# A change to a kernel

A Trainium2 kernel in raw Bass. Each change is traced through the code before it is run; then its result is given, and at the end why.

## The inputs

From the reference program:

~~~python
kernel_name = 'mk_xattn_ffn_d1_seqx_r2_e8bc42'
~~~

The reference program's inputs, by name, type and shape:

~~~text
x: float32 [4, 1024, 512]
ctx_1024: float32 [4, 1024, 512]
mask_BxS2_bf1: bool [4, 1024]
L0_ffn_wqkv: float32 [2, 512, 1536]
L0_ffn_q_scale: float32 [2, 64]
L0_ffn_k_scale: float32 [2, 64]
L0_ffn_wo: float32 [2, 512, 512]
L0_ffn_ln_g: float32 [2, 512]
L0_ffn_ln_b: float32 [2, 512]
L0_ffn_w1: float32 [2, 512, 2730]
L0_ffn_b1: float32 [2, 2730]
L0_ffn_w2: float32 [2, 1365, 512]
L0_ffn_b2: float32 [2, 512]
~~~

## The kernel

This version passes the check below. Parts that the changes do not touch are left out, as marked.

~~~python
import itertools
import numpy as np
import concourse.bass as bass
from concourse import mybir
from concourse.alu_op_type import AluOpType as ALU
F32 = mybir.dt.float32
F32R = mybir.dt.float32r
U8 = mybir.dt.uint8
ACT = mybir.ActivationFunctionType
AX = mybir.AxisListType.X
P = 128
BATCH, SEQ, DIM = 4, 1024, 512
TPB = SEQ // P
TILES = BATCH * TPB
HALF = DIM // 2
KC = DIM // P
HEADS, HD = 8, 64
QKV = 3 * HEADS * HD
HID = int(DIM * 4 * 2 / 3)
DEPTH = 2
HC = (HID + P - 1) // P
FULL = HC - 1
GROUP = 4
GROUPS = TILES // GROUP
# ... lines 25 to 30 left out
BAND_SCALE = float(np.float32(1.0) / np.sqrt(np.float32(DIM)))
WIN = 3 * P
# ... lines 33 to 38 stand in the diff
EARLY_BYTES = 37376
ATTEND_FIRST_BYTES = 20992
OUT_BYTES = 8192
def hid_rows(j):
    return min(P, HID - j * P)
# ... lines 44 to 54 left out
    def wait_ge(self, sem, value):
        if value > self.passed.get(id(sem), 0):
            self.passed[id(sem)] = value
            self.engine.wait_ge(sem, value)
class Plan:
    def __init__(self, nc, start):
        self.nc, self.at = nc, start
    def tensor(self, name, shape, dtype=F32):
        size = int(np.prod(shape[1:])) * (1 if dtype == U8 else 4)
        t = self.nc.alloc_sbuf_tensor_at(name, shape, dtype, offset=self.at)
        self.at += (size + 31) // 32 * 32
        return t
    def ring(self, name, n, shape, dtype=F32, tail=""):
        return [self.tensor(f"{name}{i}{tail}", shape, dtype) for i in range(n)]
    def pair(self, name, shape):
        at = self.at
        t = self.tensor(name, shape, F32R)
        raw = self.nc.alloc_sbuf_tensor_at(name + "_raw", shape, F32, offset=at)
# ... lines 73 to 77 left out
def window(t):
    k = t % TPB
    lo, hi = max(k - 1, 0), min(k + 1, TPB - 1)
# ... lines 81 to 85 left out
def lap(n, ring, by=16):
    return by * (n // ring + 1)
PAIRS = HEADS // 2
LATE_PAIRS = (2, 3)
PARTS = (2, 0, 1)
PROJECTED = ((0, 6, 12), (12, 17, 22), (22, 25, 29), (29, 32, 36))
def sums_at(s):
# ... lines 93 to 98 stand in the diff
    S = Sems(nc)
    fixed = Plan(nc, FREE_BASE)
    ident = fixed.tensor("ident", [P, P])
    half_power = fixed.tensor("half_power", [P, 16])
    stats = fixed.tensor("stats", [P, 2, 32])
# ... lines 104 to 106 left out
    bank_pair = nc.alloc_psum_tensor("bank_pair", [P, 2, 512], F32)[:, :, :]
    turned_pair = nc.alloc_psum_tensor("turned_pair", [P, 2, 512], F32)[:, :, :]
# ... lines 109 to 114 stand in the diff
    wqkv_h, wqkv_raw = plan.pair("wqkv_h", [P, KC, QKV])
    wqkv_l = plan.tensor("wqkv_l", [P, KC, QKV], F32R)
    at_wo = plan.at
    wo_h, wo_raw = plan.pair("wo_h", [P, KC, DIM])
# ... lines 119 to 124 left out
    def attend_weight(part):
        if part == "wo":
            return wo_h[:, :, :], wo_l[:, :, :], wo_raw[:, :, :]
        cols = slice(part * DIM, (part + 1) * DIM)
        return wqkv_h[:, :, cols], wqkv_l[:, :, cols], wqkv_raw[:, :, cols]
    B = Mem()
    plan = Plan(nc, at_late)
# ... lines 132 to 141 left out
    plan = Plan(nc, at_early)
# ... lines 143 to 159 left out
    B.moments = plan.tensor("moments", [P, 8, 16])
    assert plan.at <= SBUF_END
    attends, ffns = [], []
    for l in range(DEPTH):
        A, sfx = Mem(), f"_{l}"
        plan = Plan(nc, at_late)
        A.kT = plan.tensor("kT" + sfx, [P, 2, PAIRS, SEQ], F32R)
        A.v_rows = plan.tensor("v_rows" + sfx, [P, TPB, HEADS * HD])
        A.qT = plan.ring("qT", 2, [P, 2, DIM], F32R, sfx)
        A.far = plan.tensor("far" + sfx, [P, WIN])
        A.score = plan.ring("lscore", 4, [P, WIN], F32, sfx)
        A.prob = plan.ring("lprob", 2, [P, 2, WIN], F32, sfx)
        A.probT = plan.ring("lprobT", 2, [P, 2, WIN], F32, sfx)
        A.oT = plan.tensor("oT" + sfx, [P, 2, DIM], F32R)
        assert plan.at <= at_gain
        plan = Plan(nc, at_early)
        A.rope_cos = plan.tensor("rope_cos" + sfx, [P, TPB, 2 * HD])
        A.rope_sin = plan.tensor("rope_sin" + sfx, [P, TPB, 2 * HD])
        A.scales = plan.tensor("scales" + sfx, [P, 2 * HD])
        A.h_in = plan.ring("s_in", 2, [P, DIM], F32, sfx)
        A.hT = plan.ring("hT", 2, [P, 2, DIM], F32R, sfx)
        assert plan.at == at_early + ATTEND_FIRST_BYTES <= at_early + 2 * BLOCK_BYTES
        A.square = plan.tensor("square" + sfx, [P, 2, DIM])
        A.with_cos = plan.tensor("with_cos" + sfx, [P, 2, DIM])
        A.with_sin = plan.tensor("with_sin" + sfx, [P, 2, DIM])
        A.turned_qk = plan.tensor("turned_qk" + sfx, [P, 2, DIM])
        assert plan.at <= at_out
        plan = Plan(nc, at_out)
        A.res_in = plan.ring("s_res", 2, [P, DIM], F32, sfx)
        A.s_out = plan.ring("a_out", 2, [P, DIM], F32, sfx)
        assert plan.at <= at_top
        attends.append(A)
        Fm, sfx = Mem(), f"_f{l}"
        Fm.block_h, Fm.block_raw, Fm.block_l = ([None] * HC for _ in range(3))
# ... lines 194 to 197 left out
        plan = Plan(nc, phase_base)
# ... lines 199 to 201 left out
        Fm.h_in = plan.ring("h_in", 2, [P, DIM], F32, sfx)
        Fm.h_norm = plan.ring("h_norm", 2, [P, DIM], F32, sfx)
        assert plan.at <= at_wo
        plan = Plan(nc, at_wo)
        place_block(plan, 5)
        uT_behind_block = plan.tensor("uT2" + sfx, [P, 2, GROUP * P], F32R)
        assert plan.at <= at_late
        plan = Plan(nc, at_late)
        for j in range(6, HC):
            place_block(plan, j)
        Fm.hT = [hT_even, plan.tensor("fhT1" + sfx, [P, 2, KC, GROUP * P], F32R)]
        Fm.bias2 = plan.tensor("bias2" + sfx, [P, DIM])
        Fm.uT = plan.ring("uT", 1, [P, 2, GROUP * P], F32R, sfx)
        assert plan.at <= at_gain
        plan = Plan(nc, at_gain)
        Fm.gain = plan.tensor("gain" + sfx, [P, DIM])
        Fm.shift = plan.tensor("shift" + sfx, [P, DIM])
        assert plan.at <= at_early
        plan = Plan(nc, at_early)
        place_block(plan, 3)
        place_block(plan, 4)
        Fm.u = plan.ring("u", 2, [P, GROUP * P], F32, sfx)
        Fm.uT.append(plan.tensor("uT1" + sfx, [P, 2, GROUP * P], F32R))
        Fm.uT.append(uT_behind_block)
        Fm.gate = plan.ring("gate", 2, [P, GROUP * P], F32, sfx)
        assert plan.at <= at_out
        plan = Plan(nc, at_out)
        Fm.res = plan.ring("res", 3, [P, DIM], F32, sfx)
        Fm.x1_in = plan.tensor("x1_in" + sfx, [P, DIM]) if l == DEPTH - 1 else None
        assert plan.at <= at_top
        plan = Plan(nc, phase_base)
        Fm.res_last = plan.tensor("res_last" + sfx, [P, DIM])
        Fm.x1_last = plan.tensor("x1_last" + sfx, [P, DIM])
        plan = Plan(nc, at_top)
        place_block(plan, 0)
        Fm.bias1 = plan.tensor("bias1" + sfx, [P, 2, HC])
        assert plan.at <= SBUF_END
        ffns.append(Fm)
    def w1_part(block, j, half, c):
        n = hid_rows(j)
        at = (half * KC + c) * n
        return block[:, at:at + n]
    def w2_part(block, j):
        n = hid_rows(j)
        return block[0:n, 2 * KC * n:2 * KC * n + DIM]
    def block_piece(l, piece):
# ... lines 248 to 250 left out
        if piece == FULL:
            return [b[:, 0:2 * KC * hid_rows(FULL)] for b in three]
        return [w2_part(b, FULL) for b in three]
# ... lines 254 to 262 stand in the diff
    heads16 = lambda s: s.rearrange("p a (h d) -> p (a h) d", d=HD)
# ... lines 264 to 268 left out
    def sync_program(e):
        w = Waits(e)
        def load(to, source, sem):
            e.dma_start(to, source).then_inc(sem, 16)
        def load_attend_weights(l):
            if l:
                w.wait_ge(S("down"), GROUP * ((l * GROUPS - 1) * HC + 3))
            wq = wqkv[l].rearrange("(c p) n -> p c n", p=P)
            for order, part in enumerate(PARTS):
                cols = slice(part * DIM, (part + 1) * DIM)
# ... lines 279 to 284 left out
        def wait_stored(l, feed, t):
            for i in (t, t - 1) if t else (t,):
                n = l * TILES + i
                if feed == "ffn":
                    w.wait_ge(S("a_store", n % 2), lap(n, 2))
                elif l:
                    w.wait_ge(S("f_store", (n - TILES) % 3), lap(n - TILES, 3))
                else:
                    w.wait_ge(S("s_store", i % 2), lap(i, 2))
        def load_shifted(to, src, t, sem):
            b, r = rows(t)
            load(to[:, 0:HALF], stream[src][b, 1 + r:1 + r + P, 0:HALF], sem)
            load(to[:, HALF:], stream[src][b, r:r + P, HALF:], sem)
# ... lines 298 to 364 left out
        def attend(l):
# ... lines 366 to 374 left out
            if l:
                w.wait_ge(S("down"), GROUP * GROUPS * HC * l)
                w.wait_ge(S("f_out"), base)
                for i in range(3):
                    w.wait_ge(S("f_store", i), lap(base - 1 - (base - 1 - i) % 3, 3))
            else:
                w.wait_ge(S("mix"), TILES)
                w.wait_ge(S("x1"), TILES)
            load(A.far[:, :], consts["far"], S("far_in"))
            w.wait_ge(S("ln_normed"), base)
            load(ffns[l].gain[:, :], ln_g[l].partition_broadcast(P), S("gain_in"))
            load(ffns[l].shift[:, :], ln_b[l].partition_broadcast(P), S("gain_in"))
            for s in range(TILES + 3):
                t, tail = s - 2, s - 3
                if 0 <= t < TILES:
# ... lines 390 to 399 stand in the diff
                            w.wait_ge(S("s_normed"), TILES)
                            for k in (0, 1):
                                w.wait_ge(S("x1_store", k), lap(TILES - 2 + k, 2))
                                w.wait_ge(S("s_store", k), lap(TILES - 2 + k, 2))
                        load_block(l, 0)
# ... lines 405 to 416 stand in the diff
                        load_block(l, 4)
        def load_block(l, j):
            n, raw = hid_rows(j), ffns[l].block_raw[j]
# ... lines 420 to 425 left out
        def load_bias1(l):
            bias1 = ffns[l].bias1
            for half in (0, 1):
                v = b1[l, half * HID:(half + 1) * HID]
                load(bias1[:, half, 0:FULL], v[0:FULL * P].rearrange("(j p) -> p j", p=P), S("bias1_in"))
                load(bias1[0:hid_rows(FULL), half, FULL:HC], v[FULL * P:HID].unsqueeze(1), S("bias1_in"))
# ... lines 432 to 437 stand in the diff
            Fm, base = ffns[l], l * TILES
            def load_last_residual():
                b, r = rows(TILES - 1)
                w.wait_ge(S("up"), (l * GROUPS + GROUPS - 1) * HC)
                load(Fm.res_last[:, :], stream[2 * l + 1][b, 1 + r:1 + r + P, :], S("last_in"))
                load(Fm.x1_last[:, :], x1_dram[b, r:r + P, :], S("last_in"))
            def load_residual(t):
                n, (b, r) = base + t, rows(t)
                if n >= 3:
                    w.wait_ge(S("f_store", n % 3), lap(n - 3, 3))
# ... lines 448 to 491 left out
    def tensor_program(e):
        w = Waits(e)
        def transposes(bank, source, n, done):
            for i in range(n):
                ins = e.transpose(bank[:, i * P:(i + 1) * P], source[:, i * P:(i + 1) * P], ident[:, :])
            ins.then_inc(done, 1)
# ... lines 498 to 529 left out
        def band_scores(t):
            lo, hi, n, _ = window(t)
# ... lines 532 to 538 left out
            for c in range(KC):
                ins = products(bank[:, 0:n], [B.queryT[t % 2][:, i, c * P:(c + 1) * P] for i in (0, 1)],
                               (B.keyT_h[:, c, keys], B.keyT_l[:, c, keys]), False, c == KC - 1)
            ins.then_inc(S("scores"), 1)
        def band_total(t):
# ... lines 544 to 548 left out
            e.matmul(bank_pair[:, 0, :], B.ones[:, :], B.ctx_sum[:, :], start=True, stop=True).then_inc(S("total"), 1)
        def turn_first_rows(l):
            n = l * TILES
            w.wait_ge(S("s_in", n % 2), lap(n, 2, 32))
            if l:
# ... lines 554 to 560 stand in the diff
            for at in range(first, last):
                part, (c, i) = PARTS[at // 12], divmod(at % 12, 3)
                bank = banks[0] if part == 2 else bank_pair[:, part, :]
                if (c, i) == (0, 0):
                    w.wait_ge(S("hT_low"), n + 1)
                    w.wait_ge(S("attend_weight_high"), 4 * l + at // 12 + 1)
                    if part == 2:
                        w.wait_ge(S("v_rows"), n)
                        w.wait_ge(S("a_out"), base + max(0, t - 3))
                        if t == 0:
                            w.wait_ge(S("f_out") if l else S("keyT_low"), base - 3 if l else TILES)
                    else:
                        w.wait_ge(S("with_sin"), 2 * n - 1 + part)
# ... lines 574 to 576 left out
                cols = slice(part * DIM, (part + 1) * DIM)
                ins = e.matmul(bank, A.hT[n % 2][:, i % 2, c * P:(c + 1) * P], (wqkv_l if i == 2 else wqkv_h)[:, c, cols],
# ... lines 579 to 600 left out
        def attend(l):
            A, base = attends[l], l * TILES
            def turn_h(t):
# ... lines 604 to 614 stand in the diff
                w.wait_ge(S("hT_low"), base + min(t + 3, TILES))
# ... lines 616 to 625 left out
            def scores(t, p):
                n = base + t
                _, _, cols, first = reach(t)
# ... lines 629 to 633 left out
                for q_part, k_part in ((0, 0), (1, 0), (0, 1)):
                    for i, half in enumerate(half_of):
                        u = 8 * n + 2 * p + i
                        w.wait_ge(S("lmax"), u - 1)
                        ins = e.matmul(banks[2 + i][:, 0:cols], A.qT[n % 2][half, q_part, p * P:(p + 1) * P],
# ... lines 639 to 659 left out
            def wait_misc(t, p):
                if p == 1:
                    w.wait_ge(S("hT_low"), base + min(t + 4, TILES))
# ... lines 663 to 666 left out
            def mix(t, p):
                n = base + t
                k, tiles, _, _ = reach(t)
                wait_copied(n, p)
# ... lines 671 to 677 stand in the diff
                        ins = e.matmul(banks[5][half, p * P:(p + 1) * P],
                                       A.v_rows[:, k - tiles + 1 + j, h * HD:(h + 1) * HD],
                                       A.probT[(PAIRS * n + p) % 2][:, i, j * P:(j + 1) * P], start=j == 0, stop=j == tiles - 1)
                ins.then_inc(S("lmix"), 1)
            def project_out(t, half):
                n = base + t
                if half == 0:
                    w.wait_ge(S("oT_low"), n + 1)
# ... lines 686 to 693 stand in the diff
                if half:
                    ins.then_inc(S("wo_done"), 1)
            for s in range(TILES + 3):
                t, tail = s - 2, s - 3
                live, ended = 0 <= t < TILES, 0 <= tail < TILES
                for p in range(PAIRS):
# ... lines 700 to 711 left out
                    if p == 2 and 1 <= s <= TILES:
# ... lines 713 to 742 stand in the diff
            w.wait_ge(S("fhT_low"), n)
            w.wait_ge(S("oT_low"), (l + 1) * TILES)
# ... lines 745 to 751 stand in the diff
            bank = up_bank(m)
            w.wait_ge(S("fhT_low"), base + GROUP * (g + 1))
            wait_block(l, j)
            if 2 <= m < 4:
                w.wait_ge(S("lmax"), HEADS * (base + TILES))
            elif m == 4:
# ... lines 758 to 769 stand in the diff
                n, q = hid_rows(j), step + g * HC + j
                uT = Fm.uT[q % 3]
                w.wait_ge(S("uT_low"), q + 1)
                wait_block(l, j)
                for i in range(GROUP):
                    if j == 0:
                        if g:
                            w.wait_ge(S("f_out"), base + (g - 1) * GROUP + i + 1)
                        else:
                            w.wait_ge(S("a_out"), base + TILES)
                            w.wait_ge(S("lprobT"), PAIRS * (base + TILES))
# ... lines 781 to 786 stand in the diff
                        continue
                    for order in (0, 1):
                        up(l, g, j, order)
# ... lines 790 to 801 left out
    def scalar_program(e):
        w = Waits(e)
        def copy(to, source):
            return e.activation(to, source, ACT.Copy)
        def attend_split_begin(l, order):
            _, low, raw = attend_weight((PARTS + ("wo",))[order])
            w.wait_ge(S("wqkv_in", order), 16 * (l + 1))
            copy(low, raw).then_inc(S("attend_weight_round"), 1)
        def attend_split_finish(l, order):
            high, _, raw = attend_weight((PARTS + ("wo",))[order])
            w.wait_ge(S("attend_weight_low"), 4 * l + order + 1)
            copy(high, raw).then_inc(S("attend_weight_high"), 1)
        def ffn_split_begin(l, j):
            for piece in split_pieces(j):
                _, low, raw = block_piece(l, piece)
                w.wait_ge(S("w_in", j), 48 * (l + 1))
                copy(low, raw).then_inc(S("ffn_weight_round"), 1)
        def ffn_split_finish(l, j):
            for piece in split_pieces(j):
                high, _, raw = block_piece(l, piece)
                w.wait_ge(S("ffn_weight_low"), (HC + 1) * l + piece + 1)
                copy(high, raw).then_inc(S("ffn_weight_high"), 1)
# ... lines 824 to 846 left out
        def normalise(to, source, st):
            return e.activation(to, source, ACT.Identity, bias=st[:, 14:15], scale=st[:, 15:16])
# ... lines 849 to 862 left out
        def band_normalise_query(t):
            w.wait_ge(S("x_offset"), t + 1)
            w.wait_ge(S("x_turned"), t - 1)
            normalise(B.xn[t % 2][:, :], B.x_in[t % 7][:, :], B.moments[:, t % 4, :]).then_inc(S("xn_normed"), 1)
        def split_h(l, t):
            A, n = attends[l], l * TILES + t
            w.wait_ge(S("h_turned"), n + 1)
# ... lines 870 to 876 stand in the diff
            w.wait_ge(S("masked_diag"), 1)
            for s in range(TILES + 7):
                if 0 <= s - WEIGHTS_AT - 3 < 8:
                    order, finish = divmod(s - WEIGHTS_AT - 3, 2)
# ... lines 881 to 900 left out
        def attend(l):
            A, base = attends[l], l * TILES
            def wait_phase():
                if l:
                    w.wait_ge(S("down"), GROUP * GROUPS * HC * l)
                    w.wait_ge(S("f_out"), base)
                else:
                    w.wait_ge(S("mix"), TILES)
                    w.wait_ge(S("x1"), TILES)
            def square(t):
                n = base + t
                w.wait_ge(S("qk_projected"), n + 1)
# ... lines 913 to 918 stand in the diff
                u = 8 * n + h
# ... lines 920 to 923 left out
            def split_q(t):
# ... lines 925 to 927 left out
                copy(A.qT[n % 2][:, 0, :], turned_bank[1]).then_inc(S("qT_high"), 1)
            def split_k(t):
                n, cols = base + t, slice(t % TPB * P, (t % TPB + 1) * P)
# ... lines 931 to 955 left out
            for s in range(TILES + 3):
                t, tail = s - 2, s - 3
                live, ended = 0 <= t < TILES, 0 <= tail < TILES
                for p in range(PAIRS):
# ... lines 960 to 975 left out
                    if p == 2 and 1 <= s <= TILES:
# ... lines 977 to 997 stand in the diff
            if g >= 2:
# ... lines 999 to 1024 stand in the diff
                        split_normalised(l, (g + 1) * GROUP + (j - 3) // 2, banks[5])
                    if l + 1 < DEPTH and g == GROUPS - 1 and 5 <= j:
                        order, finish = divmod(j - 5, 2)
# ... lines 1028 to 1035 left out
    def vector_program(e):
        w = Waits(e)
        settled = itertools.count(1)
        def settle(ins):
            ins.then_inc(S("vector_settled"), 1)
# ... lines 1041 to 1055 stand in the diff
        def band_query_statistics(t):
            w.wait_ge(S("x_in", t % 7), lap(t, 7))
            band_moments(B.x_in[t % 7][:, :], B.moments[:, t % 4, :], "x", t)
# ... lines 1059 to 1071 left out
        def band_add_x(t):
            sm, x1 = B.soft[:, t % 8, :], B.x1_out[t % 2]
# ... lines 1074 to 1090 left out
        def band_turn_ctx(t):
            cols = slice(t % TPB * P, (t % TPB + 1) * P)
            w.wait_ge(S("keyT_high"), t + 1)
            low(B.keyT_l[:, :, cols], banks[0].rearrange("p (c n) -> p c n", c=KC), B.keyT_h[:, :, cols], S("keyT_low"))
        def band_exponents(t):
# ... lines 1096 to 1099 left out
            e.tensor_tensor_reduce(B.score[:, 0:n], banks[2 + t % 2][:, 0:n], B.outside[:, off:off + n], -BAND_SCALE, -MASKED,
                                   ALU.add, ALU.min, B.soft[:, t % 8, 0:1]).then_inc(S("score_max"), 1)
        def split_first_rows(l):
# ... lines 1103 to 1109 stand in the diff
                    band_query_statistics(s - 1)
                if 0 <= s - 4 < TILES:
# ... lines 1112 to 1128 left out
        def attend(l):
            A, base = attends[l], l * TILES
            def split_h(t):
# ... lines 1132 to 1138 stand in the diff
                inverse = sm[:, 16 + 2 * p:18 + 2 * p]
                w.wait_ge(S("lprob"), 8 * n + 2 * p + 2)
                e.reciprocal(inverse, sm[:, 8 + 2 * p:10 + 2 * p]).then_inc(S("rden"), 1)
                w.wait_ge(S("rden"), PAIRS * n + p + 1)
                if p in LATE_PAIRS:
                    ins = e.tensor_scalar(prob[:, 1, 0:cols], prob[:, 1, 0:cols], inverse[:, 1:2], None, ALU.mult)
                else:
                    ins = e.tensor_tensor(prob[:, :, 0:cols], prob[:, :, 0:cols],
                                          inverse.unsqueeze(2).to_broadcast([P, 2, cols]), ALU.mult)
                ins.then_inc(S("pscaled"), 1)
            def maximum(t, h):
                n, cols, sm = base + t, reach(t)[2], small[:, (base + t) % 2, :]
# ... lines 1151 to 1161 left out
            def split_k(t):
                n, cols = base + t, slice(t % TPB * P, (t % TPB + 1) * P)
# ... lines 1164 to 1168 left out
                e.tensor_reduce(norm[:, n % 2, 0:16], heads16(A.square[:, :, :]), AX, ALU.add).then_inc(S("norm_sum"), 1)
# ... lines 1170 to 1181 left out
            def add_residual(t):
                n = base + t
                w.wait_ge(S("wo_done"), n + 1)
                w.wait_ge(S("s_res", n % 2), lap(n, 2))
                if n >= 2:
                    w.wait_ge(S("a_store", n % 2), lap(n - 2, 2))
                e.tensor_tensor(A.s_out[n % 2][:, :], banks[0], A.res_in[n % 2][:, :], ALU.add).then_inc(S("a_out"), 1)
            for s in range(TILES + 3):
                t, tail = s - 2, s - 3
                live, ended = 0 <= t < TILES, 0 <= tail < TILES
                for p in range(PAIRS):
# ... lines 1193 to 1195 left out
                    if ended and p == 1:
                        split_out(tail)
# ... lines 1198 to 1203 stand in the diff
                        norm_sum(s - 1)
                    if p == 1 and s + 1 < TILES:
                        split_h(s + 1)
                    if p == 2 and 1 <= s <= TILES:
                        split_q(s - 1)
                    if ended and p == 3:
# ... lines 1210 to 1233 stand in the diff
            Fm, n = ffns[l], l * TILES + t
            st, h = stats[:, t % 2, :], Fm.h_norm[n % 2][:, :]
            w.wait_ge(S("ln_moments"), n + 1)
            w.wait_ge(S("fh_turned"), n - 1)
            w.wait_ge(S("gain_in"), 32 * (l + 1))
            settle(e.scalar_tensor_tensor(out=h, in0=Fm.h_in[n % 2][:, :], scalar=st[:, 12:13], in1=Fm.gain[:, :],
                                          op0=ALU.subtract, op1=ALU.mult))
            w.wait_ge(S("ln_rstd"), n + 1)
            e.scalar_tensor_tensor(out=h, in0=h, scalar=st[:, 15:16], in1=Fm.shift[:, :], op0=ALU.mult,
                                   op1=ALU.add).then_inc(S("ln_normed"), 1)
        def split_normalised(l, t, bank):
            n, (g, i) = l * TILES + t, divmod(t, GROUP)
# ... lines 1246 to 1263 stand in the diff
                    res = (Fm.res_last if is_last(l, g * GROUP + i) else Fm.res[n % 3])[:, :]
                    w.wait_ge(S("res_x1") if l == DEPTH - 1 else S("res_bias"), g * GROUP + i + 1 if l == DEPTH - 1 else n + 1)
                    w.wait_ge(S("down"), GROUP * (step + g * HC + FULL) + i + 1)
# ... lines 1267 to 1273 stand in the diff
                        finish_group(g - 1)
                    if g + 1 < GROUPS and j in (1, 3, 5, 7):
                        moments(l, (g + 1) * GROUP + j // 2)
# ... lines 1277 to 1288 left out
    def pool_program(e):
        w = Waits(e)
        settled = itertools.count(1)
        def settle(ins):
            ins.then_inc(S("pool_settled"), 1)
            w.wait_ge(S("pool_settled"), next(settled))
# ... lines 1295 to 1342 left out
        def attend(l):
# ... lines 1344 to 1386 left out
            for s in range(TILES + 3):
                t = s - 2
                live, projected = 0 <= t < TILES, 1 <= s <= TILES
                for p in range(PAIRS):
# ... lines 1391 to 1395 left out
                        divide(t, p)
# ... lines 1397 to 1404 stand in the diff
            Fm, base = ffns[l], l * TILES
            def residual(t):
# ... lines 1407 to 1410 left out
                else:
                    w.wait_ge(S("res_in", n % 3), lap(n, 3))
                w.wait_ge(S("bias2_in"), 16 * (l + 1))
                e.tensor_tensor(res, res, Fm.bias2[:, :], ALU.add).then_inc(S("res_bias"), 1)
# ... lines 1415 to 1448 left out
    base = (half_idx + f(0.4 * HD)) / f(1.4 * HD)
# ... lines 1450 to 1472 left out
        return nc.dram_tensor(name, a.shape, mybir.dt.from_np(a.dtype), kind="ExternalInput").ap()
# ... lines 1474 to 1479 left out
~~~

## The check

Each version is built for the chip and then run in the instruction-level simulator with its race detector on. The run must end, and the outputs must be finite and agree with the reference within bounds. A version can fail by a data race, a semaphore race, a deadlock, NaN or inf, wrong values, a read of memory that it has not written, or a refusal by the build. The simulator fills memory that was never written with NaN and refuses most reads of bytes that still belong to an earlier tile.

## Change 1, to the kernel above

~~~diff
--- before.py
+++ after.py
@@ -33,6 +33,7 @@
 FREE_BASE = 16512
 SUM_AHEAD = 4
 WEIGHTS_AT = 5
+NORMALISE_AT = 12
 SBUF_END = 229344
 BLOCK_BYTES = 2 * (2 * KC * P + DIM) * 4
 LATE_BYTES = 87040
@@ -93,6 +94,9 @@
     if s > 4:
         return (s + SUM_AHEAD - 1,) if s + SUM_AHEAD - 1 < TILES else ()
     return (2 * s - 2, 2 * s - 1) if s > 0 else ()
+def early_tile(s):
+    i, odd = divmod(s - NORMALISE_AT, 2)
+    return i if 0 <= i < GROUP and not odd else None
 def split_pieces(j):
     return (10, 11) if j == FULL else (j,)
 def build(nc, x, ctx, mask, wqkv, q_scale, k_scale, wo, ln_g, ln_b, w1, b1, w2, b2, consts, out):
@@ -109,6 +113,7 @@
     turned_bank = (turned_pair[:, 0, :], turned_pair[:, 1, :])
     banks = [nc.alloc_psum_tensor(f"bank{i}", [P, 512], F32)[:, :] for i in (0, 2, 3, 5)]
     banks = [banks[0], turned_bank[1], banks[1], banks[2], turned_bank[0], banks[3]]
+    early_dram = [nc.dram_tensor(f"early{l}", [GROUP * P, DIM], F32).ap() for l in range(DEPTH)]
     x1_dram = nc.dram_tensor("x1_dram", [BATCH, SEQ, DIM], F32).ap()
     stream = [nc.dram_tensor(f"stream{i}", [BATCH, SEQ + 1, DIM], F32).ap() for i in range(2 * DEPTH)]
     plan = Plan(nc, phase_base)
@@ -254,9 +259,13 @@
     def up_bank(m):
         return bank_pair[:, m, :] if m < 2 else banks[2 + (m + 1) % 3]
     def early_bank(t):
-        return (bank_pair[:, 0, :], bank_pair[:, 1, :], banks[0], bank_pair[:, 0, :])[t]
-    def first_rows_bank(l):
-        return banks[5] if l else turned_bank[1]
+        return (banks[0], bank_pair[:, 0, :], bank_pair[:, 0, :], bank_pair[:, 1, :])[t]
+    def early_rows(l, t):
+        return (ffns[l].h_in + ffns[l].h_norm)[t]
+    def rows_bank(l, t):
+        return banks[5] if l and t < 2 else turned_bank[1]
+    def h_in_lap(l, t):
+        return 32 * (l * (TILES - GROUP) // 2 + (t - GROUP) // 2 + 1)
     def is_last(l, t):
         return l == DEPTH - 1 and t == TILES - 1
     y_banks = [banks[0], bank_pair[:, 0, :], bank_pair[:, 1, :], banks[1]]
@@ -390,10 +399,17 @@
                     load_residual(t)
                 if s + 2 < TILES:
                     attend_load(l, s + 2)
+                i = early_tile(s)
+                if i is not None:
+                    w.wait_ge(S("norm_sum"), base + s)
+                    wait_stored(l, "ffn", i)
+                    load_shifted(A.square[:, 0, :], 2 * l + 1, i, S("early_in"))
+                    w.wait_ge(S("ln_normed"), base + i + 1)
+                    load(early_dram[l][i * P:(i + 1) * P, :], A.square[:, 1, :], S("early_store"))
                 for p in range(PAIRS):
                     if 0 <= tail < TILES and p == PAIRS - 1:
                         store(tail)
-                    if (s, p) == (TILES - 1, 0):
+                    if (s, p) == (TILES - 6, 0):
                         if l:
                             w.wait_ge(S("down"), GROUP * GROUPS * HC * l)
                         else:
@@ -405,12 +421,11 @@
                         load_bias1(l)
                     if (s, p) == (TILES, 0):
                         w.wait_ge(S("qk_projected"), base + TILES)
-                        ffn_load(l, 0)
-                        ffn_load(l, 1)
+                        w.wait_ge(S("early_store"), 16 * GROUP * (l + 1))
+                        for i in range(GROUP):
+                            load(early_rows(l, i)[:, :], early_dram[l][i * P:(i + 1) * P, :], S("early_again"))
                         load_block(l, 1)
                         load_block(l, 2)
-                    if s == TILES and p >= 2:
-                        ffn_load(l, p)
                     if (s, p) == (TILES + 1, 0):
                         w.wait_ge(S("k_turned"), base + TILES)
                         load_block(l, 3)
@@ -432,6 +447,7 @@
         def ffn_load(l, t):
             n = l * TILES + t
             w.wait_ge(S("ln_normed"), n - 1)
+            w.wait_ge(S("fh_turned"), l * TILES + GROUP)
             wait_stored(l, "ffn", t)
             load_shifted(ffns[l].h_in[n % 2], 2 * l + 1, t, S("h_in", n % 2))
         def ffn(l):
@@ -554,7 +570,7 @@
                 w.wait_ge(S("fhT_low"), n)
             else:
                 w.wait_ge(S("queryT_low"), TILES)
-            transposes(first_rows_bank(l), attends[l].h_in[n % 2], KC, S("h_turned"))
+            transposes(rows_bank(l, 0), attends[l].h_in[n % 2], KC, S("h_turned"))
         def project(l, t, first, last):
             A, base = attends[l], l * TILES
             n = base + t
@@ -604,11 +620,11 @@
                 n = base + t
                 w.wait_ge(S("s_in", n % 2), lap(n, 2, 32))
                 w.wait_ge(S("hT_low"), n)
-                if t == 1 and l:
+                if t == 2 and l:
                     w.wait_ge(S("f_out"), base)
                 if t >= 3:
                     wait_copied(n - 3, 0)
-                transposes(turned_bank[1], A.h_in[n % 2], KC, S("h_turned"))
+                transposes(rows_bank(l, t), A.h_in[n % 2], KC, S("h_turned"))
             def turn_q(t):
                 n = base + t
                 w.wait_ge(S("qk_scaled"), 2 * n + 1)
@@ -671,7 +687,7 @@
                 w.wait_ge(S("v_rows"), n + 1)
                 w.wait_ge(S("oT_low"), n)
                 if t == 0 and p == 0:
-                    w.wait_ge(S("fhT_low") if l else S("x1"), base if l else TILES)
+                    w.wait_ge(S("hT_low") if l else S("x1"), base + 2 if l else TILES)
                 for j in range(tiles):
                     for i, half in enumerate(half_of):
                         h = 2 * p + i
@@ -686,8 +702,8 @@
                     w.wait_ge(S("attend_weight_high"), 4 * (l + 1))
                     w.wait_ge(S("v_rows"), base + min(t + 4, TILES))
                     w.wait_ge(S("a_out"), n)
-                    if t >= TILES - 2:
-                        w.wait_ge(S("fhT_low"), base + 3)
+                    if t == TILES - 3:
+                        w.wait_ge(S("fhT_low"), base + 1)
                 for c in (2 * half, 2 * half + 1):
                     ins = products(banks[0], [A.oT[:, i, c * P:(c + 1) * P] for i in (0, 1)],
                                    (wo_h[:, c, :], wo_l[:, c, :]), c == 0, c == KC - 1)
@@ -713,30 +729,30 @@
                         turn_q(s - 1)
                     if p == 3 and 1 <= s <= TILES:
                         turn_k(s - 1)
-                    if (s, p) == (TILES, 3):
+                    if (s, p) == (TILES, 1):
                         turn_early(l, 0)
                         turn_early(l, 1)
-                    if s == TILES + 1 and p < 2:
-                        turn_early(l, 2 + p)
-                    if s == TILES + 1 and p >= 2:
-                        up(l, 0, 0, p - 2)
+                    if s == TILES and p >= 2:
+                        turn_early(l, p)
+                    if s == TILES + 1:
+                        up(l, 0, 0, p // 2, 2 * (p % 2), 2 * (p % 2) + 2)
                     if s < TILES and (l, s, p) > (0, 0, 0):
                         project(l, s, PROJECTED[p][1], PROJECTED[p][2])
                     if mixing:
                         mix(*before)
                     if (s, p) == (TILES + 2, 0):
                         up(l, 0, 1, 0)
-                        up(l, 0, 1, 1)
         def turn_early(l, t):
             n = l * TILES + t
-            w.wait_ge(S("ln_normed"), n + 1)
-            if t < 2:
-                w.wait_ge(S("with_sin"), 2 * (l + 1) * TILES - 1 + t)
+            w.wait_ge(S("early_again"), 16 * GROUP * (l + 1))
+            if t == 0:
+                w.wait_ge(S("v_rows"), (l + 1) * TILES)
+                w.wait_ge(S("a_out"), (l + 1) * TILES - 3)
             elif t == 2:
-                w.wait_ge(S("a_out"), (l + 1) * TILES - 2)
+                w.wait_ge(S("fhT_low"), n)
             else:
-                w.wait_ge(S("fhT_low"), n - 2)
-            transposes(early_bank(t), ffns[l].h_norm[n % 2], KC, S("fh_turned"))
+                w.wait_ge(S("with_sin"), 2 * (l + 1) * TILES - (t == 1))
+            transposes(early_bank(t), early_rows(l, t), KC, S("fh_turned"))
         def turn_normalised(l, t):
             n = l * TILES + t
             w.wait_ge(S("ln_normed"), n + 1)
@@ -745,7 +761,7 @@
             transposes(banks[5], ffns[l].h_norm[n % 2], KC, S("fh_turned"))
         def wait_block(l, j):
             w.wait_ge(S("ffn_weight_high"), (HC + 1) * l + (j + 1 if j < FULL else HC + 1))
-        def up(l, g, j, order):
+        def up(l, g, j, order, first=0, last=KC):
             Fm, base, step = ffns[l], l * TILES, l * GROUPS * HC
             n, half = hid_rows(j), 1 - order
             hT, m = Fm.hT[g % 2], 2 * (g * HC + j) + order
@@ -758,12 +774,13 @@
                 w.wait_ge(S("lprobT"), PAIRS * (base + TILES))
             elif m > 4:
                 w.wait_ge(S("u") if (m - 3) % 2 else S("gate"), step + (m - 3) // 2 + 1)
-            for c in range(KC):
+            for c in range(first, last):
                 high, low = w1_part(Fm.block_h[j], j, half, c), w1_part(Fm.block_l[j], j, half, c)
                 e.matmul(bank[0:n, :], high, hT[:, 0, c, :], start=c == 0, stop=False)
                 e.matmul(bank[0:n, :], high, hT[:, 1, c, :], start=False, stop=False)
                 ins = e.matmul(bank[0:n, :], low, hT[:, 0, c, :], start=False, stop=c == KC - 1)
-            ins.then_inc(S("up_gate") if half else S("up"), 1)
+            if last == KC:
+                ins.then_inc(S("up_gate") if half else S("up"), 1)
         def ffn(l):
             Fm, base, step = ffns[l], l * TILES, l * GROUPS * HC
             def down(g, j):
@@ -781,6 +798,7 @@
                     ins = products(y_banks[i], [uT[0:n, h, i * P:(i + 1) * P] for h in (0, 1)],
                                    (w2_part(Fm.block_h[j], j), w2_part(Fm.block_l[j], j)), j == 0, j == FULL)
                     ins.then_inc(S("down"), 1)
+            up(l, 0, 1, 1)
             for g in range(GROUPS):
                 for j in range(HC):
                     if (g, j) < (0, 2):
@@ -870,7 +888,7 @@
             w.wait_ge(S("qk_projected"), n - 1)
             if n == 0:
                 w.wait_ge(S("scores"), TILES)
-            copy(A.hT[n % 2][:, 0, :], turned_bank[1] if t else first_rows_bank(l)).then_inc(S("hT_high"), 1)
+            copy(A.hT[n % 2][:, 0, :], rows_bank(l, t)).then_inc(S("hT_high"), 1)
         def band():
             w.wait_ge(S("half_power"), 1)
             e.activation(small[:, 0, 0:16], half_power[:, :], ACT.Exp).then_inc(S("table"), 1)
@@ -913,6 +931,9 @@
                 w.wait_ge(S("norm_sum"), n)
                 if t == 0:
                     wait_phase()
+                i = early_tile(t)
+                if i is not None:
+                    w.wait_ge(S("early_store"), 16 * (l * GROUP + i + 1))
                 e.activation(flat(A.square[:, :, :]), flat(bank_pair), ACT.Square).then_inc(S("squared"), 1)
             def probabilities(t, h):
                 n, cols, sm = base + t, reach(t)[2], small[:, (base + t) % 2, :]
@@ -977,21 +998,26 @@
                         split_q(s - 1)
                     if p == 3 and 1 <= s <= TILES:
                         split_k(s - 1)
-                    if (s, p) == (TILES + 1, 0):
-                        for early in range(3):
-                            split_normalised(l, early, early_bank(early))
-                    if (s, p) == (TILES + 1, 1):
-                        split_normalised(l, 3, early_bank(3))
-                    if l and (s, p) == (0, 2):
+                    if (s, p) == (TILES, 1):
+                        split_normalised(l, 0, early_bank(0))
+                        split_normalised(l, 1, early_bank(1))
+                    if s == TILES and p >= 2:
+                        split_normalised(l, p, early_bank(p))
+                    if l and (s, p) == (1, 2):
                         attend_split_begin(l, 3)
-                    if l and (s, p) == (0, 3):
+                    if l and (s, p) == (2, 3):
                         attend_split_finish(l, 3)
-                    for j, begin, finish in ((0, (TILES - 1, 2), (TILES - 1, 3)), (1, (TILES, 2), (TILES, 3)),
-                                             (2, (TILES + 1, 0), (TILES + 1, 1)), (3, (TILES + 1, 3), (TILES + 2, 0))):
+                    for j, begin, finish in ((0, (TILES - 5, 0), (TILES - 4, 0)), (1, (TILES, 2), (TILES + 1, 2)),
+                                             (2, (TILES + 1, 0), None)):
                         if (s, p) == begin:
                             ffn_split_begin(l, j)
                         if (s, p) == finish:
                             ffn_split_finish(l, j)
+                    if (s, p) == (TILES + 2, 2):
+                        gate(l, 0, 0)
+                        split_u(l, 0, 0)
+                        ffn_split_finish(l, 2)
+                        ffn_split_begin(l, 3)
         def split_normalised(l, t, bank):
             n, (g, i) = l * TILES + t, divmod(t, GROUP)
             w.wait_ge(S("fh_turned"), n + 1)
@@ -999,26 +1025,31 @@
                 w.wait_ge(S("up"), (l * GROUPS + g - 1) * HC)
             copy(ffns[l].hT[g % 2][:, 0, :, i * P:(i + 1) * P],
                  bank.rearrange("p (c n) -> p c n", c=KC)).then_inc(S("fhT_high"), 1)
+        def gate(l, g, j):
+            Fm, step = ffns[l], l * GROUPS * HC
+            n, q = hid_rows(j), step + g * HC + j
+            w.wait_ge(S("up_gate"), q + 1)
+            w.wait_ge(S("u"), q - 1)
+            w.wait_ge(S("bias1_in"), 64 * (l + 1))
+            e.activation(Fm.gate[q % 2][0:n, :], up_bank(2 * (g * HC + j))[0:n, :], ACT.Gelu,
+                         bias=Fm.bias1[0:n, 1, j:j + 1]).then_inc(S("gate"), 1)
+        def split_u(l, g, j):
+            Fm, step = ffns[l], l * GROUPS * HC
+            n, q = hid_rows(j), step + g * HC + j
+            w.wait_ge(S("u"), q + 1)
+            w.wait_ge(S("down"), GROUP * (q - 2))
+            copy(Fm.uT[q % 3][0:n, 0, :], Fm.u[q % 2][0:n, :]).then_inc(S("uT_high"), 1)
         def ffn(l):
-            Fm, step = ffns[l], l * GROUPS * HC
-            def gate(g, j):
-                n, q = hid_rows(j), step + g * HC + j
-                w.wait_ge(S("up_gate"), q + 1)
-                w.wait_ge(S("u"), q - 1)
-                w.wait_ge(S("bias1_in"), 64 * (l + 1))
-                e.activation(Fm.gate[q % 2][0:n, :], up_bank(2 * (g * HC + j))[0:n, :], ACT.Gelu,
-                             bias=Fm.bias1[0:n, 1, j:j + 1]).then_inc(S("gate"), 1)
-            def split_u(g, j):
-                n, q = hid_rows(j), step + g * HC + j
-                w.wait_ge(S("u"), q + 1)
-                w.wait_ge(S("down"), GROUP * (q - 2))
-                copy(Fm.uT[q % 3][0:n, 0, :], Fm.u[q % 2][0:n, :]).then_inc(S("uT_high"), 1)
             for g in range(GROUPS):
                 for j in range(HC):
+                    if (g, j) == (0, 0):
+                        continue
                     if g == 0 and 4 <= j + 1 < HC:
                         ffn_split_finish(l, j + 1)
-                    gate(g, j)
-                    split_u(g, j)
+                    gate(l, g, j)
+                    split_u(l, g, j)
+                    if (g, j) == (0, 1):
+                        ffn_split_finish(l, 3)
                     if g == 0 and 4 <= j + 2 < HC:
                         ffn_split_begin(l, j + 2)
                     if g + 1 < GROUPS and j in (3, 5, 7, 9):
@@ -1041,15 +1072,26 @@
             w.wait_ge(S("vector_settled"), next(settled))
         def low(to, source, high, done):
             e.tensor_tensor(to, source, high.bitcast(F32), ALU.subtract).then_inc(done, 1)
-        def attend_split(l, order):
+        def attend_split(l, order, quarter=None):
             _, lo, raw = attend_weight((PARTS + ("wo",))[order])
             w.wait_ge(S("attend_weight_round"), 4 * l + order + 1)
-            low(lo, raw, lo, S("attend_weight_low"))
-        def ffn_split(l, j):
+            if quarter is None:
+                low(lo, raw, lo, S("attend_weight_low"))
+            else:
+                ins = e.tensor_tensor(lo[:, quarter, :], raw[:, quarter, :], lo[:, quarter, :].bitcast(F32), ALU.subtract)
+                if quarter == KC - 1:
+                    ins.then_inc(S("attend_weight_low"), 1)
+        def ffn_split(l, j, third=None):
             for piece in split_pieces(j):
                 _, lo, raw = block_piece(l, piece)
                 w.wait_ge(S("ffn_weight_round"), (HC + 1) * l + piece + 1)
-                low(lo, raw, lo, S("ffn_weight_low"))
+                if third is None:
+                    low(lo, raw, lo, S("ffn_weight_low"))
+                else:
+                    cols = slice(third * DIM, (third + 1) * DIM)
+                    ins = e.tensor_tensor(lo[:, cols], raw[:, cols], lo[:, cols].bitcast(F32), ALU.subtract)
+                    if third == 2:
+                        ins.then_inc(S("ffn_weight_low"), 1)
         def band_moments(source, st, name, t):
             settle(e.bn_stats(st[:, 0:6], source))
             e.bn_aggr(st[:, 12:14], st[:, 0:6]).then_inc(S(name + "_moments"), 1)
@@ -1103,7 +1145,7 @@
             n = l * TILES
             h = attends[l].hT[n % 2]
             w.wait_ge(S("hT_high"), n + 1)
-            low(h[:, 1, :], first_rows_bank(l), h[:, 0, :], S("hT_low"))
+            low(h[:, 1, :], rows_bank(l, 0), h[:, 0, :], S("hT_low"))
         def band():
             for s in range(TILES + 7):
                 if 0 <= s - 1 < TILES:
@@ -1132,7 +1174,7 @@
                 n = base + t
                 h = A.hT[n % 2]
                 w.wait_ge(S("hT_high"), n + 1)
-                low(h[:, 1, :], turned_bank[1], h[:, 0, :], S("hT_low"))
+                low(h[:, 1, :], rows_bank(l, t), h[:, 0, :], S("hT_low"))
             def divide(t, p):
                 n, sm, cols = base + t, small[:, (base + t) % 2, :], reach(t)[2]
                 prob = A.prob[(PAIRS * n + p) % 2]
@@ -1198,6 +1240,13 @@
                     if p in (0, 2) and 1 <= s <= TILES:
                         rope(s - 1, p // 2, A.with_cos, A.rope_cos, "with_cos")
                         rope(s - 1, p // 2, A.with_sin, A.rope_sin, "with_sin")
+                    for j, steps in ((0, ((TILES - 5, 1), (TILES - 5, 2), (TILES - 5, 3))),
+                                     (1, ((TILES, 3), (TILES + 1, 0), (TILES + 1, 1))),
+                                     (2, ((TILES + 1, 2), (TILES + 1, 3), (TILES + 2, 0)))):
+                        if (s, p) in steps:
+                            ffn_split(l, j, steps.index((s, p)))
+                    if l and (s, p) in ((1, 3), (2, 0), (2, 1), (2, 2)):
+                        attend_split(l, 3, ((1, 3), (2, 0), (2, 1), (2, 2)).index((s, p)))
                     if live:
                         divide(t, p)
                     if p == 0 and 1 <= s <= TILES:
@@ -1210,24 +1259,36 @@
                         add_residual(tail)
                     if p == 3 and 1 <= s <= TILES:
                         split_k(s - 1)
-                    if s == TILES and p or (s, p) == (TILES + 1, 0):
-                        normalise(l, (p - 1) % PAIRS)
-                    if s == TILES:
-                        moments(l, p)
-                    if (s, p) == (TILES + 1, 0):
-                        for early in range(3):
-                            split_normalised(l, early, early_bank(early))
-                    if (s, p) == (TILES + 1, 1):
-                        split_normalised(l, 3, early_bank(3))
-                    if l and (s, p) == (0, 2):
-                        attend_split(l, 3)
-                    for j, begin in ((0, (TILES - 1, 2)), (1, (TILES, 2)), (2, (TILES + 1, 0)), (3, (TILES + 1, 3))):
-                        if (s, p) == begin:
-                            ffn_split(l, j)
+                    if early_tile(s) is not None and p == 1:
+                        early_centre(l, early_tile(s))
+                    if early_tile(s) is not None and p == 2:
+                        early_scale(l, early_tile(s))
+                    if (s, p) == (TILES, 1):
+                        split_normalised(l, 0, early_bank(0))
+                        split_normalised(l, 1, early_bank(1))
+                    if s == TILES and p >= 2:
+                        split_normalised(l, p, early_bank(p))
+                    if (s, p) == (TILES + 2, 2):
+                        make_u(l, 0, 0)
+        def early_centre(l, t):
+            n, square = l * TILES + t, attends[l].square
+            st = stats[:, t % 2, :]
+            w.wait_ge(S("early_in"), 32 * (l * GROUP + t + 1))
+            settle(e.bn_stats(st[:, 0:6], square[:, 0, :]))
+            e.bn_aggr(st[:, 12:14], st[:, 0:6]).then_inc(S("ln_moments"), 1)
+            w.wait_ge(S("ln_moments"), n + 1)
+            w.wait_ge(S("gain_in"), 32 * (l + 1))
+            settle(e.scalar_tensor_tensor(out=square[:, 1, :], in0=square[:, 0, :], scalar=st[:, 12:13], in1=ffns[l].gain[:, :],
+                                          op0=ALU.subtract, op1=ALU.mult))
+        def early_scale(l, t):
+            h = attends[l].square[:, 1, :]
+            w.wait_ge(S("ln_rstd"), l * TILES + t + 1)
+            e.scalar_tensor_tensor(out=h, in0=h, scalar=stats[:, t % 2, 15:16], in1=ffns[l].shift[:, :], op0=ALU.mult,
+                                   op1=ALU.add).then_inc(S("ln_normed"), 1)
         def moments(l, t):
             Fm, n = ffns[l], l * TILES + t
             st = stats[:, t % 2, :]
-            w.wait_ge(S("h_in", n % 2), lap(n, 2, 32))
+            w.wait_ge(S("h_in", n % 2), h_in_lap(l, t))
             settle(e.bn_stats(st[:, 0:6], Fm.h_in[n % 2][:, :]))
             e.bn_aggr(st[:, 12:14], st[:, 0:6]).then_inc(S("ln_moments"), 1)
         def normalise(l, t):
@@ -1246,18 +1307,21 @@
             hT, cols = ffns[l].hT[g % 2], slice(i * P, (i + 1) * P)
             w.wait_ge(S("fhT_high"), n + 1)
             low(hT[:, 1, :, cols], bank.rearrange("p (c n) -> p c n", c=KC), hT[:, 0, :, cols], S("fhT_low"))
+        def make_u(l, g, j):
+            Fm, n, q = ffns[l], hid_rows(j), (l * GROUPS + g) * HC + j
+            w.wait_ge(S("gate"), q + 1)
+            w.wait_ge(S("up"), q + 1)
+            w.wait_ge(S("uT_low"), q - 1)
+            e.scalar_tensor_tensor(out=Fm.u[q % 2][0:n, :], in0=up_bank(2 * (g * HC + j) + 1)[0:n, :],
+                                   scalar=Fm.bias1[0:n, 0, j:j + 1], in1=Fm.gate[q % 2][0:n, :], op0=ALU.add,
+                                   op1=ALU.mult).then_inc(S("u"), 1)
+        def split_u(l, g, j):
+            Fm, n, q = ffns[l], hid_rows(j), (l * GROUPS + g) * HC + j
+            uT = Fm.uT[q % 3]
+            w.wait_ge(S("uT_high"), q + 1)
+            low(uT[0:n, 1, :], Fm.u[q % 2][0:n, :], uT[0:n, 0, :], S("uT_low"))
         def ffn(l):
             Fm, base, step = ffns[l], l * TILES, l * GROUPS * HC
-            def gated(g, j):
-                n, q = hid_rows(j), step + g * HC + j
-                u, uT = Fm.u[q % 2], Fm.uT[q % 3]
-                w.wait_ge(S("gate"), q + 1)
-                w.wait_ge(S("up"), q + 1)
-                w.wait_ge(S("uT_low"), q - 1)
-                e.scalar_tensor_tensor(out=u[0:n, :], in0=up_bank(2 * (g * HC + j) + 1)[0:n, :], scalar=Fm.bias1[0:n, 0, j:j + 1],
-                                       in1=Fm.gate[q % 2][0:n, :], op0=ALU.add, op1=ALU.mult).then_inc(S("u"), 1)
-                w.wait_ge(S("uT_high"), q + 1)
-                low(uT[0:n, 1, :], u[0:n, :], uT[0:n, 0, :], S("uT_low"))
             def finish_group(g):
                 for i in range(GROUP):
                     n = base + g * GROUP + i
@@ -1267,7 +1331,11 @@
                     e.tensor_tensor(res, y_banks[i], res, ALU.add).then_inc(S("f_out"), 1)
             for g in range(GROUPS):
                 for j in range(HC):
-                    gated(g, j)
+                    if (g, j) > (0, 0):
+                        make_u(l, g, j)
+                    split_u(l, g, j)
+                    if (g, j) == (0, 0):
+                        ffn_split(l, 3)
                     if g == 0 and 4 <= j + 2 < HC:
                         ffn_split(l, j + 2)
                     if g and j == 0:
@@ -1397,8 +1465,8 @@
                     if p == 2 and projected:
                         rotate(s - 1, 1)
                         scale_rotated(s - 1, 1)
-                    if s == TILES:
-                        inverse_deviation(l, p)
+                    if early_tile(s) is not None and p == 1:
+                        inverse_deviation(l, early_tile(s))
         def inverse_deviation(l, t):
             reciprocal_deviation(stats[:, t % 2, :], "ln", l * TILES + t).then_inc(S("ln_rstd"), 1)
         def ffn(l):
~~~

### Trace

1. The diff in order.
- `NORMALISE_AT`, `early_tile`: tiles 0..3 map to steps 12, 14, 16, 18.
- `early_dram`: new DRAM scratch per layer.
- `early_bank`, `early_rows`, `rows_bank`, `h_in_lap`: PSUM banks and counts move.
- Sync attend: early loads into `A.square[:, 0, :]`, stores from `[:, 1, :]`, block 0 at step 26, reload at step 32; `ffn_load` gains a `fh_turned` wait.
- Tensor: `rows_bank`, waits in `mix` and `project_out`, `turn_early` at step 32, `up` in halves, the last `up(l, 0, 1, 1)` moved to ffn.
- Scalar: `square` waits `early_store`; splits move; `gate(l, 0, 0)` and `split_u(l, 0, 0)` enter attend at (TILES + 2, 2).
- Vector: splits in thirds and quarters; `early_centre`, `early_scale`; `make_u(l, 0, 0)` at (TILES + 2, 2).
- Pool: `inverse_deviation` at step 12 and on.

2. Is `A.square` free for the early DMA? At s = 12 sync waits `S("norm_sum"), base + s`, so sums of tiles 0..11 are read. The next writer is `square(12)`, and `early_tile(12)` = 0 makes it wait `early_store` 16*(l*4 + 1). At s = 18, i = 3, the bounds are norm_sum base+18 and early_store 16*(l*4 + 4). A middle step such as 13 has no early tile. The vector reads only after `early_in` 32*(l*4 + t + 1). The store follows `ln_normed` base+i+1. Both neighbours of the window are closed.

3. Does the early chain stall? Sync at step 12 has already issued `attend_load(l, 14)`, and it blocks until the vector reaches (12, 2). The vector's `add_residual(8)` at (11, 3) needs the store of tile 6, issued at step 9. The Pool's deviation at (12, 1) feeds `early_scale` at (12, 2). No cycle appears in printed lines.

4. Are the reloaded rows correct? Sync waits `early_store` 16*GROUP*(l+1), then issues four loads into h_in[0], h_in[1], h_norm[0], h_norm[1]. `turn_early` waits for 64*(l+1), every byte of all four. `qk_projected` base+32 precedes them, so the projection weights under these rows are dead. For t = 4, `ffn_load` waits `fh_turned` l*32+4. `h_in_lap(0, 4)` = 32, `h_in_lap(0, 31)` = 32*14, `h_in_lap(1, 4)` = 32*15: 14 loads per slot per layer, consistent.

5. PSUM in `turn_early`. Tile 0 takes banks[0] after v_rows and a_out 29 (l = 0), so tile 28 has been drained; `project_out(29, 0)` waits fhT_low base+1. Where project_out stands within the step is left out. Tile 1 takes pair 0 after with_sin 63, tile 2 pair 0 after fhT_low 2, tile 3 pair 1 after with_sin 64. `up` at step 33 waits fhT_low 4 before it uses both pair banks. The reused banks are drained first.

6. Split `up`: (33,0) runs c = 0, 1, (33,1) runs c = 2, 3 and increments `up_gate`; (33,2) and (33,3) do the other order and increment `up`. Start is at c = 0 and stop at c = 3. Block width is 2*4*128 + 512 = 1536, three thirds of 512, with the increment on the last third. Quarters of wo match KC = 4. The Trainium skill calls the VectorE queue strict FIFO.

7. The moved `gate` and `make_u` write `Fm.gate[0]` and `Fm.u[0]`. Relative to at_early: two blocks take 24576 B, u is 24576..28672, uT1 28672..32768, gate[0] 32768..34816. Attend holds square, with_cos, with_sin and turned_qk from 20992 to 37376. The last reader of turned_qk is `turn_k(31)` at (32, 3), before `up` on the tensor queue, and `gate` waits `up_gate`. The with_cos and with_sin products have been consumed to form that operand. This place closes.

8. The moved `split_u` writes `Fm.uT[q % 3][0:n, 0, :]`. For l = 0, q = 0, so uT[0], which lies in the at_late plan. Do attend buffers there still live at (34, 2)?
- HID = 1365, HC = 11, FULL = 10, last block 85 rows.
- Blocks 6..9: 4 * 12288 = 49152. Block 10: 2 * 4768 = 9536 if trimmed to its rows, 12288 if not (the placement body is left out). fhT1 16384, bias2 2048.
- uT[0] therefore starts at 77120 (trimmed) or 79872 (full); its half 0 is 2048 B: 77120..79168 or 79872..81920.
- Attend: kT 32768, v_rows to 49152, qT to 57344, far to 58880, score to 65024, prob to 71168, probT to 77312, oT 77312..81408.
Either size puts uT[0]'s first half on top of `A.oT`.

9. Who reads oT at that moment? Step 34 has tail = 31. The vector runs `split_out(31)` at (34, 1), and `project_out(31, half)` needs `S("oT_low"), n + 1` with n = 31, so its matmuls on `A.oT[:, i, ...]` come only after that. They end with `wo_done` 32, which the vector waits for in `add_residual(31)` at (34, 3).

10. Does anything make `split_u(0, 0, 0)` wait for those matmuls? Its own waits are `S("u"), 1` and `S("down"), -8`, the latter empty. `u` comes from `make_u`, whose waits are `gate` 1, `up` 1 and `uT_low` -1. `gate` waits `up_gate` 1, incremented at tensor (33, 1), `u` -1, and `bias1_in`. `up` 1 comes from (33, 3). All of these tensor increments precede `project_out(31)`. The vector reaches `make_u` at (34, 2), before `add_residual` at (34, 3), so no `wo_done` 32 lies on the path. Before the change the u work ran in ffn, behind `add_residual(31)` on the vector queue; the move drops that order.

11. Could layer 1 hide it? There q = 88 and 88 % 3 = 1, so uT1 in the early area is used, clear of oT. Layer 0 runs first with slot 0, so the conflict remains. The Trainium skill says engines run in parallel and are ordered only by semaphores, so ScalarE may overwrite oT while TensorE still reads it.

12. Remaining: `rows_bank` gives banks[5] for t = 0, 1 at l = 1; `mix(0, 0)` waits `hT_low` base+2, and `turn_h(2)` waits `f_out` before taking turned_bank[1]. The users agree on the bank.

13. Weighing: the early path, reload and bank moves hold in printed lines. The unordered scalar write into oT's bytes against the final output projection of layer 0 is the fault met first; a race detector should report it even if the timing happened to be benign. Wrong values would be only a secondary symptom. The forecast is a data race.

Verdict before the run: it fails with a data race (chance of passing: 8 in 100).

### Result

The version failed with a data race.

~~~text
RaceCondition: Single-core race (core 0)
WRITE(uT0_f0_163) without proper synchronization with prior op READ(oT_0_115) which is PE instruction #5167, but this WRITE is only synchronized with PE instructions through #5152.
Prior Instruction I-8108 :  PE Matmult out=[dt.float32@bank0_set:[[512, 128], [1, 512]]] in=[dt.float32r@wo_l_59_set:[[2048, 128], [1, 512]], dt.float32r@oT_0_115_set:[[1024, 128], [1, 128]]] start_tensor_calc=False stop_tensor_calc=False tile_size=(128, 128) tile_position=(0, 0) 
Current Instruction I-22273 : ACT Activation wait:S[u]>=1 out=[dt.float32r@uT0_f0_163_set:[[1024, 128], [1, 512]]] in=[dt.float32@u0_f0_172_set:[[512, 128], [1, 512]], 0, 1, 0] func=ActivationFunctionType.Copy  update:S[uT_high]++1
~~~

## Trying a fix

Steps 8 to 10 found it. The message's ACT write to `uT0_f0` is the moved `split_u(0, 0, 0)`, and PE #5167, reading `oT_0`, belongs to `project_out`; synchronization reaches only #5152. A repair can supply `wo_done` 32 before that copy; waiting at the moved call leaves `gate` early.

~~~diff
--- before.py
+++ after.py
@@ -1016,4 +1016,5 @@
                     if (s, p) == (TILES + 2, 2):
                         gate(l, 0, 0)
+                        w.wait_ge(S("wo_done"), (l + 1) * TILES)
                         split_u(l, 0, 0)
                         ffn_split_finish(l, 2)
~~~

`wo_done` rises once per tile, so `(l + 1) * TILES` marks the last projection, and earlier `mix` reads of `probT` precede it on the tensor queue. Deadlock is unlikely: the write had passed `u`, so the vector's `split_out(31)` at (34, 1) is behind it, and no printed wait of `project_out(31)` needs later scalar work. Layer 1, where `turn_h(1)` lost its `f_out` wait, may hide a second fault in left-out lines. Chance of passing: 86 in 100.

The patched version passed the check.

The run bears out the cause: with `wo_done` awaited, the race is gone. It was not run on a chip. This cures the fault and keeps `gate` early. It gives up the overlap of this copy, and of the block 2 and block 3 splits queued behind it, with the last projection. Layer 1's slot 1 is clear of `A.oT`, so that wait adds unneeded order there. Its lost `f_out` wait showed no second fault.

## Why change 1 failed

Bytes that two buffers share may be rewritten by a compute engine only after every earlier access to them by another engine is known to have finished; a semaphore that says the new data is ready does not say so by itself. Before the change the copy waited for `u` from `gated`, which followed `add_residual(31)` and its `wo_done` wait on the vector queue. A chip could be harmed: the Trainium skill (Trainium Architecture — The Big Picture) says engines synchronise only through semaphores.

The trace in hindsight. The forecast was right, and by the real cause. Step 10 decided it; steps 8 and 9 supplied the overlap and the reader, and step 11 rightly confined the conflict to layer 0. The numbers hold when recounted: 49152 + 9536 + 16384 + 2048 = 77120, or 79872 untrimmed; 88 % 3 = 1.

Step 8 left the last block's size open because the placement body is left out; both sizes gave the same finding. Steps 3 and 5 also leaned on left-out lines. The message gives no tile, but `add_residual(30)` waits for `wo_done` 31 at (33, 3), ahead of `make_u` on the vector queue, so only tile 31's projection was left unordered.

To carry over. When work is moved from a later phase into an earlier one, overlay its destination buffers on the earlier phase's layout, and check that its waits or its new queue position put it after every earlier access to those bytes, since order that only the old queue position gave may be lost.
